# A change to a kernel

A Trainium2 kernel in raw Bass. Each change is traced through the code before it is run; then its result is given, and at the end why.

## The inputs

From the reference program:

~~~python
kernel_name = 'mk_adj_preln_d4_adj_r2_c0e44f'
~~~

The reference program's inputs, by name, type and shape:

~~~text
x: float32 [8, 1024, 128]
adj: float32 [8, 1024, 1024]
L0_gnn_epsilon: float32 []
L0_gnn_W1: float32 [128, 512]
L0_gnn_b1: float32 [512]
L0_gnn_rms_weight: float32 [512]
L0_gnn_W2: float32 [512, 128]
L0_gnn_b2: float32 [128]
L1_gnn_W: float32 [128, 128]
L1_gnn_conv_w: float32 [4]
L1_gnn_conv_b: float32 [1]
L2_gnn_w_se: float32 [3, 128]
L2_gnn_b_se: float32 [3]
L2_gnn_conv1_w: float32 [128, 128, 1]
L2_gnn_bn1_g: float32 [128]
L2_gnn_bn1_b: float32 [128]
L2_gnn_bn1_m: float32 [128]
L2_gnn_bn1_v: float32 [128]
L2_gnn_conv2_w: float32 [128, 128, 17]
L2_gnn_bn2_g: float32 [128]
L2_gnn_bn2_b: float32 [128]
L2_gnn_bn2_m: float32 [128]
L2_gnn_bn2_v: float32 [128]
L2_gnn_w_msg: float32 [128, 128]
L2_gnn_b_msg: float32 [128]
L2_gnn_w_ih: float32 [384, 256]
L2_gnn_b_ih: float32 [384]
L2_gnn_w_hh: float32 [384, 128]
L2_gnn_b_hh: float32 [384]
L3_gnn_W1: float32 [128, 128]
L3_gnn_W2: float32 [128, 128]
L3_gnn_w3: float32 [256, 1]
~~~

## The kernel

This version passes the check below. Parts that the changes do not touch are left out, as marked.

~~~python
from contextlib import ExitStack
import concourse.bass as bass
from concourse import mybir
ALU = mybir.AluOpType
ACT = mybir.ActivationFunctionType
F32 = mybir.dt.float32
F32R = mybir.dt.float32r
BF16 = mybir.dt.bfloat16
P = 128
B, N, D, H = 8, 1024, 128, 512
NB = N // P
HALF = N // 2
HB = NB // 2
HC = H // P
# ... lines 15 to 19 left out
W_MLP1, W_MLP2, W_HOP, W_CONV1, W_CONV2 = 0, HC, 2 * HC, 2 * HC + 1, 2 * HC + 2
# ... lines 21 to 27 left out
COLS = dict(b1=(0, HC), rms=(4, HC), b2=(8, 1), bn1=(9, 4), bn2=(13, 4), bih=(17, 3), bhh=(20, 3),
# ... lines 29 to 33 left out
        self.sem, self.per = ctx.enter_context(nc.semaphore(name)), per
    def at(self, b, n):
        return self.sem, b * self.per + n
def order():
    p = [("p_load",)] + [("p_ln", 0, t) for t in range(3)] + [("p_h0t", t) for t in range(2)]
    for k in range(NB + 1):
        p += [("p_adj", k)] if k < NB else []
        p += [("p_prod0", k - 1)] if k > 0 else []
    p += [("p_deg",)] + [("p_agg", t) for t in range(3)]
    z = [[("p_z", f, c) for c in range(HC)] for f in range(2)]
    rms = [[("p_rms", f, t) for t in range(3)] for f in range(2)]
    silu = [[("p_silu", f, t) for t in range(9)] for f in range(2)]
    p += z[0] + rms[0] + silu[0][:3] + z[1][:2] + silu[0][3:6] + z[1][2:] + silu[0][6:] + rms[1] + silu[1]
# ... lines 47 to 63 stand in the diff
                q += [("q_edge", s // 2 - 1, v) for v in (4, 5)]
# ... lines 65 to 71 stand in the diff
        while n < len(p) and places[n] <= m:
            out.append(p[n])
            n += 1
        out += q[m:m + 1]
    return out
BODY = beside(P_STEPS, Q_STEPS, [round(n * len(Q_STEPS) / len(P_STEPS)) for n in range(len(P_STEPS))]) + P_LAST
def build(nc, x, adj, adj_t, wpack, l3pack, cpack, cols, out):
    ctx = ExitStack()
    with ctx:
        base = (nc.sbuf_base + 63) // 64 * 64
        top = [base]
        def room(nbytes):
# ... lines 84 to 86 left out
        def tile(name, shape, dt, at=None):
            n = 4 if dt in (F32, F32R) else 2
            for s in shape[1:]:
                n *= s
            return nc.alloc_sbuf_tensor_at(name, shape, dt, offset=room(n) if at is None else at)
# ... lines 92 to 106 left out
        row_in = tile("row_in", [P, 2, N], F32)
# ... lines 108 to 110 left out
        at = room(KB4)
        hrow = tile("hrow", [P, N], F32, at)
        th = tile("th", [P, 2, HALF], F32, at)
        at = room(KB4)
        ta = tile("ta", [P, N], F32, at)
        sqt = tile("sqt", [P, HALF], F32, at + 4 * HALF)
        at = room(HC * HALF * 4)
        zb = tile("zb", [P, HC, HALF], F32, at)
# ... lines 119 to 121 left out
        at = room(KB4)
        s_hi = tile("s_hi", [P, 2, HALF], F32R, at)
        s_lo = tile("s_lo", [P, 2, HALF], F32R)
# ... lines 125 to 128 left out
        at = room(2 * KB4)
# ... lines 130 to 134 left out
        at = room(4 * WIDE * 2 + 2 * KB4)
# ... lines 136 to 144 left out
        a_lo = tile("a_lo", [P, 3, HALF], F32R, at3)
# ... lines 146 to 149 left out
        at = room(KB4)
        t1 = tile("t1", [P, N], F32, at)
        urep = tile("urep", [P, N], F32, at)
        at = room(2 * KB4 + 2 * HALF * 4)
        hq = tile("hq", [P, N], F32, at)
        tmp1 = tile("tmp1", [P, N], F32, at)
        tmp2 = tile("tmp2", [P, N], F32, at + KB4)
        a_f = tile("a_f", [P, 3, HALF], F32, at)
        a_hi = tile("a_hi", [P, 3, HALF], F32R, at + 12 * HALF)
        gate = tile("gate", [P, 3, HALF], F32, at)
        pre = tile("pre", [P, 2, N], F32, at)
        ot = tile("ot", [P, HALF], F32, at + 2 * KB4)
        stat = [tile(f"stat{s}", [P, NB, 6], F32) for s in "pq"]
        mv = [tile(f"mv{s}", [P, NB, 2], F32) for s in "pq"]
        ve = [tile(f"ve{s}", [P, NB], F32) for s in "pq"]
        rstd = [tile(f"rstd{s}", [P, NB], F32) for s in "pq"]
        ve4 = tile("ve4", [P, HB], F32)
# ... lines 167 to 173 stand in the diff
        psum3 = tile("psum3", [P, NB], F32)
        rinv = tile("rinv", [P, NB], F32)
        carrier = tile("carrier", [P, 2], F32)
        nc_left = nc.sbuf_usable_end - top[0]
        assert nc_left >= 0, nc_left
        ident, ones = const[:, C_ID, :], const[:, C_ONE, :]
        def psum(name):
            return ctx.enter_context(nc.psum_tensor(name, [P, 2, HALF], F32))
        acc_p, tr_p, acc_q, tr_q = psum("acc_p"), psum("tr_p"), psum("acc_q"), psum("tr_q")
        def flat(t):
            return t[:, :, :].rearrange("p f n -> p (f n)")
        def blocks(t):
# ... lines 186 to 198 left out
        S = {}
        def sig(name, per=1):
            S[name] = Signal(ctx, nc, name, per)
            return S[name]
# ... lines 203 to 206 left out
        row_got = [sig(f"row_got{s}", 16 * NB) for s in range(2)]
        out_sent = sig("out_sent", 16)
        LN = [dict(stats=sig(f"ln{i}_stats"), mean=sig(f"ln{i}_mean"), var=sig(f"ln{i}_var"),
                   rstd=sig(f"ln{i}_rstd"), scaled=sig(f"ln{i}_scaled"), h=sig(f"ln{i}_h")) for i in range(4)]
# ... lines 211 to 216 left out
        z_done = sig("z_done", 2 * HC); zb_ok = sig("zb_ok", 2 * HC); sq_ok = sig("sq_ok", 2 * HC)
        sq_added = sig("sq_added", 2 * (HC - 1))
        ms_done = sig("ms_done", 2); ms_read = sig("ms_read", 2); r4_ok = sig("r4_ok", 2); diag_ok = sig("diag_ok", 2)
        rep_done = sig("rep_done", 2); u_ok = sig("u_ok", 2 * HC); th_ok = sig("th_ok", 2 * HC)
        silu_ok = sig("silu_ok", 2 * HC); s_hi_ok = sig("s_hi_ok", 2 * HC); s_lo_ok = sig("s_lo_ok", 2 * HC)
        w2_done = sig("w2_done", 2 * HC); y0_ok = sig("y0_ok", 2)
        y0_turned = sig("y0_turned"); x1_ok = sig("x1_ok")
        hop_copied = sig("hop_copied", 2 * HOPS); hop_turned = sig("hop_turned", 2 * HOPS)
        hop_scaled = sig("hop_scaled", 2 * HOPS); hop_ok = sig("hop_ok", 2 * HOPS)
        yt_turned = sig("yt_turned"); l1_done = sig("l1_done"); l1_biased = sig("l1_biased"); l1_leaky = sig("l1_leaky")
        rdeg_ok = sig("rdeg_ok"); x2_ok = sig("x2_ok")
        ht_turned = sig("ht_turned", 2); ht32_ok = sig("ht32_ok"); ht_hi_ok = sig("ht_hi_ok", 2); ht_lo_ok = sig("ht_lo_ok", 2)
        s_done = sig("s_done"); s_ok = sig("s_ok"); ss_ok = sig("ss_ok"); ss_hi_ok = sig("ss_hi_ok"); ss_lo_ok = sig("ss_lo_ok")
        rl_done = sig("rl_done"); r32_ok = sig("r32_ok"); l32_ok = sig("l32_ok"); r_hi_ok = sig("r_hi_ok"); l_hi_ok = sig("l_hi_ok")
# ... lines 231 to 237 stand in the diff
        gate_done = sig("gate_done", 2); gate_th = sig("gate_th", 2); gate_r = sig("gate_r", 2); gate_n_in = sig("gate_n_in", 2)
# ... lines 239 to 245 stand in the diff
        block = ctx.enter_context(nc.Block())
        def walk(eng, steps):
            def go(names, bp, bq):
                for name, *args in names:
                    if name in steps:
                        steps[name](bp if name[0] == "p" else bq, *args)
            go(P_STEPS + P_LAST, 0, None)
            with eng.Fori(1, B) as i:
                go(BODY, i, i - 1)
            go(Q_STEPS, None, B - 1)
        @block.sync
        def _(sp):
# ... lines 258 to 264 left out
            def p_adj(b, k):
# ... lines 266 to 268 left out
            def q_ker(b, u):
                if u % 2 == 1 or u >= 2 * NB:
                    return
                m = u // 2
                if m >= 2:
                    sp.wait_ge(*a_m_ok.at(b, 2 * (m - 1)))
                else:
                    sp.wait_ge(*x2_ok.at(b, 1))
                sp.dma_start(row_in[:, m % 2, :], adj_t[b, m * P:(m + 1) * P, :]).then_inc(row_got[m % 2].sem, 16)
            def q_att(b, i, t):
                if t != 0:
                    return
                if i >= 2:
                    sp.wait_ge(*mask_ok.at(b, i - 1))
                else:
                    sp.wait_ge(*a_m_ok.at(b, 2 * (NB - 1 + i)))
                sp.dma_start(row_in[:, i % 2, :], adj[b, i * P:(i + 1) * P, :]).then_inc(row_got[i % 2].sem, 16)
# ... lines 286 to 289 left out
            walk(sp, dict(p_load=p_load, p_adj=p_adj, q_ker=q_ker, q_att=q_att, q_edge=q_edge))
            sp.wait_ge(*out_sent.at(B, 0))
        @block.gpsimd
        def _(pool):
# ... lines 294 to 297 left out
            def ln(b, i, t):
# ... lines 299 to 303 left out
            def p_adj(b, k):
                pool.wait_ge(*adj_got[k % 2].at(b, 16 * (k // 2 + 1)))
                if k == 1:
                    pool.wait_ge(*x2_ok.at(b, 0))
                    pool.tensor_tensor(dacc[:, :], adj_in[:, 0, :], adj_in[:, 1, :], ALU.add).then_inc(deg_added.sem, 2)
                if k > 1:
                    pool.wait_ge(*deg_added.at(b, k))
                    pool.tensor_tensor(dacc[:, :], dacc[:, :], adj_in[:, k % 2, :], ALU.add).then_inc(deg_added.sem, 1)
            def p_z(b, f, c):
                if c > 0:
                    pool.wait_ge(*sq_ok.at(b, HC * f + c + 1))
                    pool.tensor_tensor(sqsum[:, :], sqsum[:, :], sqt[:, :], ALU.add).then_inc(sq_added.sem, 1)
            def p_rms(b, f, t):
# ... lines 317 to 328 stand in the diff
            act.activation(w_hi[:, 0:NW_IN, :], stage_w[:, :, :], ACT.Copy).then_inc(w_hi_ok.sem, 1)
            act.activation(pat[:, :, :], const[:, C_PL:C_PR + 1, :], ACT.Copy).then_inc(set_act.sem, 1)
            def ln(b, i, t):
                h = hrow if i < 2 else hq
                if t == 1:
                    act.wait_ge(*LN[i]["scaled"].at(b, 1))
                    act.activation(h[:, :], h[:, :], ACT.Relu).then_inc(LN[i]["h"].sem, 1)
                    if i != 2:
                        act.wait_ge(*LN[i]["h"].at(b, 1))
                    if i == 0:
                        act.activation(y_hi[:, :], h[:, :], ACT.Copy).then_inc(y_hi_ok.sem, 1)
                    if i == 1:
                        act.activation(y_hi[:, :], h[:, :], ACT.Identity, scale=c_("hop", HOPS)).then_inc(y_hi_ok.sem, 1)
                    if i == 3:
                        act.activation(g_hi[:, :], h[:, :], ACT.Copy).then_inc(h3_hi_ok.sem, 1)
            def p_adj(b, k):
# ... lines 345 to 349 left out
            def p_h0t(b, t):
                if t == 1:
                    act.wait_ge(*h0_turned.at(b, 1))
                    act.activation(ta[:, :], flat(tr_p), ACT.Identity, scale=c_("eps")).then_inc(eh_ok.sem, 1)
# ... lines 354 to 357 left out
            def p_z(b, f, c):
                act.wait_ge(*z_done.at(b, HC * f + c + 1))
# ... lines 360 to 364 left out
                act.activation(zb[:, c, :], tr_p[:, c % 2, :], ACT.Identity, bias=c_("b1", c)).then_inc(zb_ok.sem, 1)
                if c > 1:
                    act.wait_ge(*sq_added.at(b, (HC - 1) * f + c - 1))
                dst = sqsum[:, :] if c == 0 else sqt[:, :]
                act.activation(dst, tr_p[:, c % 2, :], ACT.Square, bias=c_("b1", c)).then_inc(sq_ok.sem, 1)
            def p_silu(b, f, t):
                if t in (0, 4):
                    for c in (t // 2, t // 2 + 1):
                        act.wait_ge(*u_ok.at(b, HC * f + c + 1))
                        if HC * f + c >= 2:
                            act.wait_ge(*s_lo_ok.at(b, HC * f + c - 1))
                        act.activation(th[:, c % 2, :], zb[:, c, :], ACT.Tanh).then_inc(th_ok.sem, 1)
                if t in (2, 6):
                    for c in ((t - 2) // 2, (t - 2) // 2 + 1):
                        act.wait_ge(*silu_ok.at(b, HC * f + c + 1))
                        if HC * f + c >= 2:
                            act.wait_ge(*w2_done.at(b, HC * f + c - 1))
                        act.activation(s_hi[:, c % 2, :], th[:, c % 2, :], ACT.Copy).then_inc(s_hi_ok.sem, 1)
                if t == 8:
                    act.wait_ge(*w2_done.at(b, HC * (f + 1)))
                    act.activation(ta[:, fs(f)], acc_p[:, 1, :], ACT.Identity, bias=c_("b2")).then_inc(y0_ok.sem, 1)
# ... lines 386 to 395 left out
            def p_out(b, t):
                if t == 1:
                    act.wait_ge(*l1_done.at(b, 1))
                    act.activation(tg[:, :], flat(acc_p), ACT.Identity, bias=c_("hop_b")).then_inc(l1_biased.sem, 1)
# ... lines 400 to 405 left out
            def q_s(b, t):
                if t == 1:
                    act.wait_ge(*s_done.at(b, 1))
                    act.activation(tmp1[:, :], flat(acc_q), ACT.Square, bias=c_("bse")).then_inc(ss_ok.sem, 1)
                    act.activation(t1[:, :], flat(acc_q), ACT.Identity, bias=c_("bse")).then_inc(s_ok.sem, 1)
                    act.wait_ge(*ss_ok.at(b, 1))
                    act.activation(ss_hi[:, :], tmp1[:, :], ACT.Copy).then_inc(ss_hi_ok.sem, 1)
                if t == 5:
                    act.wait_ge(*r32_ok.at(b, 1))
                    act.activation(ker_r[:, :], tmp1[:, :], ACT.Copy).then_inc(r_hi_ok.sem, 1)
                    act.wait_ge(*l32_ok.at(b, 1))
                    act.activation(ker_l[:, :], tmp2[:, :], ACT.Copy).then_inc(l_hi_ok.sem, 1)
            def q_msg(b, t):
                if t == 2:
                    act.wait_ge(*msg_b.at(b, 1))
                    act.activation(g_hi[:, :], t1[:, :], ACT.Relu).then_inc(msg_hi_ok.sem, 1)
            def q_ker(b, s):
# ... lines 423 to 429 stand in the diff
                    act.wait_ge(*a_m_ok.at(b, u + 1))
                    if u >= 3:
                        act.wait_ge(*ker_done.at(b, u - 2))
                    act.activation(a_hi[:, u % 3, :], a_f[:, u % 3, :], ACT.Copy).then_inc(a_hi_ok.sem, 1)
            def q_nmp(b, t):
                if t == 0:
                    act.wait_ge(*ker_done.at(b, 2 * NB))
                    act.activation(nmp_hi[:, :], flat(acc_q), ACT.Copy).then_inc(nmp_hi_ok.sem, 1)
            def q_conv1(b, t):
                if t == 1:
                    act.wait_ge(*c1_done.at(b, 1))
                    act.activation(t1[:, :], flat(tr_q), ACT.Relu, bias=x_(X_B1), scale=x_(X_SC1)).then_inc(c1_f_ok.sem, 1)
# ... lines 442 to 449 left out
            def q_gru(b, f, t):
                if t == 1:
                    act.wait_ge(*gate_done.at(b, f + 1))
                    if f == 1:
                        act.wait_ge(*gru_ok.at(b, 1))
                    act.activation(gate[:, 0, :], tr_q[:, 0, :], ACT.Tanh, bias=x_(X_BR), scale=0.5)
                    act.activation(gate[:, 2, :], acc_q[:, 1, :], ACT.Identity, bias=x_(X_BHN), scale=0.5)
                    act.activation(gate[:, 1, :], tr_q[:, 1, :], ACT.Tanh, bias=x_(X_BZ), scale=0.5).then_inc(gate_th.sem, 1)
                if t == 3:
                    act.wait_ge(*gate_n_in.at(b, f + 1))
                    act.activation(gate[:, 2, :], gate[:, 2, :], ACT.Tanh, bias=c_("bih", 2)).then_inc(gate_n.sem, 1)
            def q_rep(b, t):
                if t == 1:
                    act.wait_ge(*rep_s_done.at(b, 1))
                    act.activation(urep[:, :], flat(tr_q), ACT.Copy).then_inc(rep_s_ok.sem, 1)
# ... lines 465 to 473 stand in the diff
            def q_edge(b, q, v):
                if v < 4:
                    n = 4 * q + v
                    act.wait_ge(*p_turned.at(b, n + 1))
                    if n >= 2:
                        act.wait_ge(*edge_done.at(b, n - 1))
                    act.activation(pt_hi[:, n % 2, :], tr_q[:, n % 2, :], ACT.Copy).then_inc(pt_hi_ok.sem, 1)
                if v == 4:
                    act.wait_ge(*edge_done.at(b, 4 * (q + 1)))
                    if q == 3:
                        act.wait_ge(*ot_turned.at(b, 1))
                    act.activation(ot[:, :], acc_q[:, q // 2, :], ACT.Copy).then_inc(ot_ok.sem, 1)
            walk(act, dict(p_ln=ln, p_adj=p_adj, p_h0t=p_h0t, p_agg=p_agg, p_z=p_z, p_silu=p_silu,
                           p_hop=p_hop, p_out=p_out, q_ln=ln, q_ht=q_ht, q_s=q_s,
                           q_msg=q_msg, q_ker=q_ker, q_nmp=q_nmp, q_conv1=q_conv1, q_xc=q_xc, q_gru=q_gru,
                           q_rep=q_rep, q_att=q_att, q_edge=q_edge))
        @block.vector
        def _(dve):
# ... lines 492 to 498 left out
            dve.tensor_scalar(colx[:, X_V:X_V + 1], col[:, bn[1] + 3:bn[1] + 4], BN_EPS, None, ALU.add)
            dve.tensor_scalar(colx[:, X_V + 1:X_V + 2], col[:, bn[2] + 3:bn[2] + 4], BN_EPS, None, ALU.add).then_inc(bn_v.sem, 1)
            dve.wait_ge(bn_r.sem, 1)
            for n, (sc, sh) in {1: (X_SC1, X_B1), 2: (X_SC2, X_B2)}.items():
                g = bn[n]
                then(dve.tensor_tensor(x_(sc), col[:, g:g + 1], colx[:, X_V + 1 + n:X_V + 2 + n], ALU.mult))
                then(dve.tensor_tensor(x_(sh), col[:, g + 2:g + 3], x_(sc), ALU.mult))
                then(dve.tensor_tensor(x_(sh), col[:, g + 1:g + 2], x_(sh), ALU.subtract))
            for g, at in ((0, X_BR), (1, X_BZ)):
                then(dve.tensor_tensor(x_(at), c_("bih", g), c_("bhh", g), ALU.add))
                then(dve.tensor_scalar(x_(at), x_(at), 0.5, None, ALU.mult))
            then(dve.tensor_scalar(x_(X_BHN), c_("bhh", 2), 0.5, None, ALU.mult))
            then(dve.tensor_scalar(colx[:, X_RMS:X_RMS + HC], col[:, COLS["rms"][0]:COLS["rms"][0] + HC], 0.5, None, ALU.mult))
# ... lines 512 to 515 left out
            for n in range(2):
                then(dve.tensor_tensor_reduce(out=stage_v[:, 0, :], in0=stage_l3[:, n, :], in1=stage_l3[:, 2 + n, :],
                                              scale=1.0, scalar=0.0, op0=ALU.mult, op1=ALU.add,
                                              accum_out=colx[:, X_V + n:X_V + n + 1]))
                then(dve.tensor_scalar(stage_v[:, 1, :], ones, x_(X_V + n), None, ALU.mult))
                then(dve.tensor_copy(w_hi[:, NW_IN + n, :], stage_v[:, 1, :]))
                then(dve.tensor_tensor(w_lo[:, NW_IN + n, :], stage_v[:, 1, :], w_hi[:, NW_IN + n, :], ALU.subtract))
            dve.wait_ge(w_hi_ok.sem, 1)
            dve.tensor_tensor(w_lo[:, 0:NW_IN, :], stage_w[:, :, :], w_hi[:, 0:NW_IN, :], ALU.subtract).then_inc(w_ok.sem, 1)
            def ln(b, i, t):
                g, s = i // 2, LN[i]
                src, dst = (xp, hrow) if i < 2 else (xq, hq)
                if t == 0:
# ... lines 529 to 538 left out
                    dve.tensor_scalar(ve[g][:, :], mv[g][:, :, 1], LN_EPS, None, ALU.add).then_inc(s["var"].sem, 1)
                if t == 1:
                    dve.wait_ge(*s["rstd"].at(b, 1))
                    for j in range(NB):
                        last = dve.tensor_scalar(dst[:, ks(j)], src[:, j, :], mv[g][:, j, 0:1], rstd[g][:, j:j + 1],
                                                 ALU.subtract, ALU.mult)
                    last.then_inc(s["scaled"].sem, 1)
                if t == 2 and i == 0:
                    dve.wait_ge(*y_hi_ok.at(b, Y_H0))
                    dve.tensor_tensor(y_lo[:, :], hrow[:, :], y_hi[:, :], ALU.subtract).then_inc(y_lo_ok.sem, 1)
                if t == 2 and i == 1:
                    dve.wait_ge(*y_hi_ok.at(b, Y_W3H))
                    dve.scalar_tensor_tensor(y_lo[:, :], hrow[:, :], c_("hop", HOPS), y_hi[:, :],
                                             ALU.mult, ALU.subtract).then_inc(y_lo_ok.sem, 1)
                if t == 2 and i == 3:
                    dve.wait_ge(*h3_hi_ok.at(b, 1))
                    dve.tensor_tensor(g_lo[:, :], hq[:, :], g_hi[:, :], ALU.subtract).then_inc(h3_lo_ok.sem, 1)
            def p_adj(b, k):
                dve.wait_ge(*adj_hi_ok.at(b, k + 1))
                dve.tensor_tensor(adj_lo[:, k, :], adj_in[:, k % 2, :], adj_hi[:, k, :], ALU.subtract).then_inc(adj_lo_ok.sem, 1)
            def p_deg(b):
                dve.wait_ge(*deg_summed.at(b, 1))
                dve.tensor_scalar(dg[:, 0, :], tr_p[:, 0, 0:NB], 1.0, None, ALU.mult).then_inc(deg_ch.sem, 1)
                dve.wait_ge(*deg_ch.at(b, 1))
                dve.tensor_scalar(dg[:, 1, :], dg[:, 0, :], DEG_EPS, None, ALU.add)
# ... lines 564 to 566 left out
                dve.tensor_tensor(dg[:, 4, :], dg[:, 0, :], dg[:, 3, :], ALU.mult).then_inc(deg_ch.sem, 1)
                dve.wait_ge(*deg_ch.at(b, 3))
                dve.tensor_scalar(dg[:, 3, :], dg[:, 3, :], -1.0, 1.0, ALU.mult, ALU.add).then_inc(deg_ch.sem, 1)
                dve.wait_ge(*deg_ch.at(b, 4))
                dve.tensor_tensor(dg[:, 4, :], dg[:, 4, :], dg[:, 3, :], ALU.add).then_inc(deg_ch.sem, 1)
                dve.wait_ge(*deg_ch.at(b, 5))
                dve.reciprocal(dg[:, 5, :], dg[:, 4, :]).then_inc(deg_ch.sem, 1)
            def p_agg(b, t):
                if t == 0:
                    dve.wait_ge(*eh_ok.at(b, 1))
                    for f in range(2):
                        dve.wait_ge(*prod_done.at(b, f + 1))
                        dve.tensor_tensor(ta[:, fs(f)], acc_p[:, f, :], ta[:, fs(f)], ALU.add).then_inc(agg_ok.sem, 1)
                if t == 2:
                    dve.wait_ge(*y_hi_ok.at(b, Y_AGG))
                    dve.tensor_tensor(y_lo[:, :], ta[:, :], y_hi[:, :], ALU.subtract).then_inc(y_lo_ok.sem, 1)
            def p_rms(b, f, t):
                if t == 0:
                    dve.wait_ge(*ms_done.at(b, f + 1))
                    dve.tensor_scalar(ve4[:, :], tr_p[:, 0, 0:HB], 1.0 / H, RMS_EPS, ALU.mult, ALU.add).then_inc(ms_read.sem, 1)
                if t == 1:
                    dve.wait_ge(*r4_ok.at(b, f + 1))
                    shape = [P, HB, P]
                    dve.tensor_tensor(sqsum[:, :].rearrange("p (j c) -> p j c", c=P), const[:, C_ID:C_ID + 1, :].to_broadcast(shape),
                                      r4[:, :].unsqueeze(2).to_broadcast(shape), ALU.mult).then_inc(diag_ok.sem, 1)
                if t == 2:
                    dve.wait_ge(*rep_done.at(b, f + 1))
                    dve.wait_ge(*zb_ok.at(b, HC * (f + 1)))
                    for c in range(HC):
                        dve.scalar_tensor_tensor(zb[:, c, :], zb[:, c, :], x_(X_RMS + c), acc_p[:, 0, :],
                                                 ALU.mult, ALU.mult).then_inc(u_ok.sem, 1)
            def p_silu(b, f, t):
                if t in (1, 5):
                    for c in ((t - 1) // 2, (t - 1) // 2 + 1):
# ... lines 601 to 610 stand in the diff
                    dve.tensor_tensor(xp[:, :, :], xp[:, :, :], blocks(tr_p), ALU.add).then_inc(x1_ok.sem, 1)
            def p_hop(b, h, t):
                if t == 2:
                    for f in range(2):
                        n = 2 * (h - 1) + f + 1
                        dve.wait_ge(*hop_turned.at(b, n))
                        shape = [P, HB, P]
                        dve.tensor_tensor(tg[:, fs(f)].rearrange("p (j c) -> p j c", c=P),
                                          tr_p[:, f, :].rearrange("p (j c) -> p j c", c=P),
                                          dg[:, 2, f * HB:(f + 1) * HB].unsqueeze(2).to_broadcast(shape), ALU.mult).then_inc(hop_scaled.sem, 1)
                    for f in range(2):
                        n = 2 * (h - 1) + f + 1
                        dve.wait_ge(*hop_scaled.at(b, n))
                        dve.scalar_tensor_tensor(tg[:, fs(f)], hrow[:, fs(f)], c_("hop", HOPS - h), tg[:, fs(f)],
                                                 ALU.mult, ALU.add).then_inc(hop_ok.sem, 1)
                if t == 4 and h < HOPS:
                    dve.wait_ge(*y_hi_ok.at(b, Y_W3H + h))
                    dve.tensor_tensor(y_lo[:, :], tg[:, :], y_hi[:, :], ALU.subtract).then_inc(y_lo_ok.sem, 1)
                if t == 5 and h == HOPS:
                    dve.wait_ge(*y_hi_ok.at(b, Y_T))
                    dve.tensor_tensor(y_lo[:, :], flat(tr_p), y_hi[:, :], ALU.subtract).then_inc(y_lo_ok.sem, 1)
            def p_out(b, t):
                if t == 2:
                    dve.wait_ge(*l1_biased.at(b, 1))
                    dve.scalar_tensor_tensor(tg[:, :], tg[:, :], 0.2, tg[:, :], ALU.mult, ALU.max).then_inc(l1_leaky.sem, 1)
                if t == 3:
                    dve.wait_ge(*deg_ch.at(b, 6))
                    dve.wait_ge(*out_sent.at(b, 0))
                    dve.tensor_copy(rdeg[:, :], dg[:, 5, :]).then_inc(rdeg_ok.sem, 1)
                    dve.wait_ge(*l1_leaky.at(b, 1))
                    dve.tensor_tensor(xq[:, :, :], xp[:, :, :], blocks(tg), ALU.add).then_inc(x2_ok.sem, 1)
            def q_ht(b, n, t):
                if t == 2:
# ... lines 644 to 646 left out
                    dve.tensor_tensor(ht_lo[:, :], ht32[:, :] if n == 0 else flat(tr_q), ht_hi[:, :], ALU.subtract).then_inc(ht_lo_ok.sem, 1)
            def q_s(b, t):
                if t == 2:
                    dve.wait_ge(*ss_hi_ok.at(b, 1))
                    dve.tensor_tensor(ss_lo[:, :], tmp1[:, :], ss_hi[:, :], ALU.subtract).then_inc(ss_lo_ok.sem, 1)
                if t == 4:
                    dve.wait_ge(*rl_done.at(b, 1))
                    dve.wait_ge(*ss_lo_ok.at(b, 1))
                    dve.tensor_tensor(tmp1[:, :], t1[:, :], flat(tr_q), ALU.add).then_inc(r32_ok.sem, 1)
                    dve.scalar_tensor_tensor(tmp2[:, :], t1[:, :], 2.0, flat(acc_q), ALU.mult, ALU.add).then_inc(l32_ok.sem, 1)
                if t == 6:
                    dve.wait_ge(*r_hi_ok.at(b, 1))
                    for a in (32, 96):
                        dve.tensor_tensor(ker_r[a:a + 32, :], tmp1[a:a + 32, :], ker_r[a:a + 32, :], ALU.subtract)
                    dve.wait_ge(*l_hi_ok.at(b, 1))
                    dve.tensor_tensor(ker_l[64:128, :], tmp2[64:128, :], ker_l[64:128, :], ALU.subtract).then_inc(rl_ok.sem, 1)
            def q_msg(b, t):
                if t == 1:
                    dve.wait_ge(*msg_done.at(b, 1))
                    dve.tensor_tensor(blocks(t1), blocks(acc_q), const[:, C_MSG:C_MSG + 1, :].to_broadcast([P, NB, P]),
                                      ALU.add).then_inc(msg_b.sem, 1)
                if t == 3:
                    dve.wait_ge(*msg_hi_ok.at(b, 1))
                    dve.scalar_tensor_tensor(g_lo[:, :], t1[:, :], 0.0, g_hi[:, :], ALU.max, ALU.subtract).then_inc(msg_lo_ok.sem, 1)
            def q_ker(b, s):
                if s < 2 * NB:
                    m = s // 2
                    if s % 2 == 0:
                        dve.wait_ge(*row_got[m % 2].at(b, 16 * (m // 2 + 1)))
# ... lines 676 to 684 stand in the diff
                    dve.tensor_tensor(nmp_lo[:, :], flat(acc_q), nmp_hi[:, :], ALU.subtract).then_inc(nmp_lo_ok.sem, 1)
            def q_conv1(b, t):
                if t == 2:
                    dve.wait_ge(*c1_hi_ok.at(b, 1))
                    dve.tensor_tensor(c1_lo[:, PAD:PAD + N], t1[:, :], c1_hi[:, PAD:PAD + N], ALU.subtract).then_inc(c1_lo_ok.sem, 1)
            def q_xc(b, f, t):
                if t == 0:
                    if f == 0:
                        dve.wait_ge(*c1_lo_ok.at(b, 1))
                    dve.wait_ge(*c2_done.at(b, f + 1))
                    dve.scalar_tensor_tensor(t1[:, fs(f)], acc_q[:, f, :], x_(X_SC2), ht32[:, fs(f)],
                                             ALU.mult, ALU.add).then_inc(xc_sum.sem, 1)
                if t == 2:
                    dve.wait_ge(*xc_hi_ok.at(b, f + 1))
                    dve.tensor_tensor(g_lo[:, fs(f)], t1[:, fs(f)], g_hi[:, fs(f)], ALU.subtract).then_inc(xc_lo_ok.sem, 1)
            def q_gru(b, f, t):
                if t == 2:
                    dve.wait_ge(*gate_th.at(b, f + 1))
                    dve.scalar_tensor_tensor(gate[:, 2, :], gate[:, 0, :], 1.0, gate[:, 2, :], ALU.add, ALU.mult).then_inc(gate_r.sem, 1)
                    dve.wait_ge(*gate_r.at(b, f + 1))
                    dve.tensor_tensor(gate[:, 2, :], acc_q[:, 0, :], gate[:, 2, :], ALU.add).then_inc(gate_n_in.sem, 1)
                if t == 4:
                    dve.wait_ge(*gate_d.at(b, f + 1))
                    dve.scalar_tensor_tensor(gate[:, 1, :], gate[:, 1, :], 1.0, gate[:, 0, :], ALU.add, ALU.mult).then_inc(gate_zd.sem, 1)
                    dve.wait_ge(*gate_zd.at(b, f + 1))
                    dve.scalar_tensor_tensor(t1[:, fs(f)], gate[:, 1, :], 0.5, gate[:, 2, :], ALU.mult, ALU.add).then_inc(gru_ok.sem, 1)
            def q_x3(b, t):
                if t == 1:
                    dve.wait_ge(*gru_turned.at(b, 1))
# ... lines 714 to 742 stand in the diff
                                             scalar=-3e38, op0=ALU.add, op1=ALU.max, accum_out=amax[:, i:i + 1]).then_inc(att_ok.sem, 1)
                    dve.wait_ge(*att_ok.at(b, i + 1))
                    dve.tensor_scalar(nmax[:, i:i + 1], amax[:, i:i + 1], -1.0, None, ALU.mult).then_inc(nmax_ok.sem, 1)
            def q_edge(b, q, v):
                f = q // 2
                if v < 4:
                    n = 4 * q + v
                    dve.wait_ge(*pt_hi_ok.at(b, n + 1))
                    dve.tensor_tensor(pt_lo[:, n % 2, :], tr_q[:, n % 2, :], pt_hi[:, n % 2, :], ALU.subtract).then_inc(pt_lo_ok.sem, 1)
                if v == 4:
                    dve.wait_ge(*prow_ok.at(b, HB * (f + 1)))
                    dve.reciprocal(rinv[:, f * HB:(f + 1) * HB], psum3[:, f * HB:(f + 1) * HB]).then_inc(rinv_ok.sem, 1)
                if v == 5:
                    dve.wait_ge(*rinv_ok.at(b, f + 1))
                    dve.wait_ge(*ot_turned.at(b, f + 1))
                    for j in range(HB):
                        n = f * HB + j
                        last = dve.scalar_tensor_tensor(xq[:, n, :], tr_q[:, 0, ks(j)], rinv[:, n:n + 1], xq[:, n, :], ALU.mult, ALU.add)
                    last.then_inc(out_ok.sem, 1)
            walk(dve, dict(p_ln=ln, p_adj=p_adj, p_deg=p_deg, p_agg=p_agg, p_rms=p_rms, p_silu=p_silu, p_x1=p_x1,
                           p_hop=p_hop, p_out=p_out, q_ln=ln, q_ht=q_ht, q_s=q_s, q_msg=q_msg,
                           q_ker=q_ker, q_nmp=q_nmp, q_conv1=q_conv1, q_xc=q_xc, q_gru=q_gru, q_x3=q_x3,
                           q_att=q_att, q_edge=q_edge))
        @block.tensor
        def _(pe):
# ... lines 768 to 801 left out
            def p_prod(b, h, f):
                if f == 0:
                    pe.wait_ge(*y_lo_ok.at(b, Y_W3H + h - 1))
                if h == 1:
                    pe.wait_ge(*(u_ok.at(b, 2 * HC) if f == 0 else y0_ok.at(b, 2)))
# ... lines 807 to 812 left out
            def p_z(b, f, c):
# ... lines 814 to 818 left out
                if HC * f + c >= 2:
                    pe.wait_ge(*sq_ok.at(b, HC * f + c - 1))
                weight(tr_p[:, c % 2, :], W_MLP1 + c, y_hi[:, fs(f)], y_lo[:, fs(f)]).then_inc(z_done.sem, 1)
            def p_rms(b, f, t):
                if t == 0:
                    pe.wait_ge(*sq_added.at(b, (HC - 1) * (f + 1)))
# ... lines 825 to 827 left out
                if t == 1:
                    pe.wait_ge(*diag_ok.at(b, f + 1))
                    pe.wait_ge(*(agg_ok.at(b, 2) if f == 0 else u_ok.at(b, HC)))
                    pe.matmul(acc_p[:, 0, :], ones, sqsum[:, :], start=True, stop=True).then_inc(rep_done.sem, 1)
            def p_silu(b, f, t):
                if t in (3, 7):
                    for c in ((t - 3) // 2, (t - 3) // 2 + 1):
                        if f == 1 and c == 0:
                            pe.wait_ge(*y0_ok.at(b, 1))
                        pe.wait_ge(*s_lo_ok.at(b, HC * f + c + 1))
                        weight(acc_p[:, 1, :], W_MLP2 + c, s_hi[:, c % 2, :], s_lo[:, c % 2, :], c == 0, c == HC - 1).then_inc(w2_done.sem, 1)
# ... lines 839 to 855 left out
            def p_out(b, t):
# ... lines 857 to 884 left out
            def q_msg(b, t):
                if t == 0:
                    pe.wait_ge(*l32_ok.at(b, 1))
                    for j in range(NB):
                        last = three(acc_q[:, j // HB, ks(j % HB)], ht_hi[:, ks(j)], ht_lo[:, ks(j)],
                                     w_hi[:, W_MSG, :], w_lo[:, W_MSG, :], True, True)
                    last.then_inc(msg_done.sem, 1)
            def q_ker(b, s):
                if s < 2 * NB:
                    if s == 0:
                        pe.wait_ge(*rl_ok.at(b, 1))
# ... lines 896 to 907 stand in the diff
                if t == 0:
                    pe.wait_ge(*a_f_ok.at(b, 2 * NB))
                    for f in range(2):
                        last = weight(tr_q[:, f, :], W_CONV1, ht_hi[:, fs(f)], ht_lo[:, fs(f)])
                    last.then_inc(c1_done.sem, 1)
            def q_conv2(b, f, part):
                if f == 0 and part == 0:
                    pe.wait_ge(*c1_lo_ok.at(b, 1))
                    pe.wait_ge(*nmp_lo_ok.at(b, 1))
                for t in TAP_PARTS[part]:
                    at = f * HALF + t
# ... lines 919 to 921 left out
            def q_gru(b, f, t):
# ... lines 923 to 950 left out
            def q_edge(b, q, v):
# ... lines 952 to 959 left out
                if v == 0:
                    pe.wait_ge(*prow_ok.at(b, 2 * (q + 1)))
                    if q == 0:
                        pe.wait_ge(*rep_s_ok.at(b, 2))
# ... lines 964 to 984 left out
            walk(pe, dict(p_h0t=p_h0t, p_prod0=p_prod0, p_deg=p_deg, p_prod=p_prod, p_z=p_z, p_rms=p_rms, p_silu=p_silu,
                          p_x1=p_x1, p_hop=p_hop, p_out=p_out, q_ht=q_ht, q_s=q_s, q_msg=q_msg, q_ker=q_ker,
                          q_conv1=q_conv1, q_conv2=q_conv2, q_gru=q_gru, q_x3=q_x3, q_rep=q_rep, q_edge=q_edge))
def kernel(**inputs):
# ... lines 989 to 993 left out
    mats = [a["L0_gnn_W1"][:, c * P:(c + 1) * P] for c in range(HC)]
    mats += [a["L0_gnn_W2"][c * P:(c + 1) * P, :] for c in range(HC)]
# ... lines 996 to 1020 left out
    columns = [a["L0_gnn_b1"].reshape(HC, P), a["L0_gnn_rms_weight"].reshape(HC, P), a["L0_gnn_b2"][None]]
# ... lines 1022 to 1027 left out
    arrays = dict(x=a["x"], adj=a["adj"], adj_t=a["adj"].transpose(0, 2, 1), wpack=wpack, l3pack=l3pack,
# ... lines 1029 to 1036 left out
~~~

## The check

Each version is built for the chip and then run in the instruction-level simulator with its race detector on. The run must end, and the outputs must be finite and agree with the reference within bounds. A version can fail by a data race, a semaphore race, a deadlock, NaN or inf, wrong values, a read of memory that it has not written, or a refusal by the build. The simulator fills memory that was never written with NaN and refuses most reads of bytes that still belong to an earlier tile.

## Change 1, to the kernel above

~~~diff
--- before.py
+++ after.py
@@ -47,17 +47,18 @@
     p += [("p_x1", t) for t in range(2)] + [("p_ln", 1, t) for t in range(3)]
     for h in range(1, HOPS + 1):
         p += [("p_prod", h, 0), ("p_hop", h, 0), ("p_prod", h, 1)] + [("p_hop", h, t) for t in range(1, 6)]
+    p += [("p_out", t) for t in range(3)]
     q = [("q_ln", 2, t) for t in range(2)] + [("q_ht", 0, t) for t in range(3)] + [("q_s", t) for t in range(7)]
-    q += [("q_msg", t) for t in range(4)] + [("q_ker", u) for u in range(2 * NB + 2)]
+    q += [("q_msg", t) for t in range(4)] + [("q_ker", u) for u in range(2 * NB + 3)]
     q += [("q_nmp", t) for t in range(2)] + [("q_conv1", t) for t in range(3)]
     for f in range(2):
         q += [("q_conv2", f, t) for t in range(len(TAP_PARTS))] + [("q_xc", f, t) for t in range(3)]
     q += [("q_gru", f, t) for f in range(2) for t in range(5)] + [("q_x3", t) for t in range(2)]
     q += [("q_ln", 3, t) for t in range(3)] + [("q_ht", 1, t) for t in range(3)] + [("q_rep", t) for t in range(2)]
     for s in range(NB + 2):
-        for t in (2, 1, 0):
-            if 0 <= s - t < NB:
-                q.append(("q_att", s - t, t))
+        for t, back in ((3, 2), (1, 1), (2, 1), (0, 0)):
+            if 0 <= s - back < NB:
+                q.append(("q_att", s - back, t))
         if s >= 3 and s % 2 == 1:
             q += [("q_edge", s // 2 - 1, v) for v in range(4)]
             if s % 4 == 1:
@@ -65,7 +66,7 @@
     return p, q
 TAP_PARTS = [range(0, 3), range(3, 6), range(6, 9), range(9, 12), range(12, 15), range(15, TAPS)]
 P_STEPS, Q_STEPS = order()
-P_LAST = [("p_out", t) for t in range(4)]
+P_LAST = [("p_out", 3)]
 def beside(p, q, places):
     out, n = [], 0
     for m in range(len(q) + 1):
@@ -167,7 +168,6 @@
         r4 = tile("r4", [P, HB], F32)
         dg = tile("dg", [P, 6, NB], F32)
         rdeg = tile("rdeg", [P, NB], F32)
-        s2raw = tile("s2raw", [P, NB], F32)
         s2 = tile("s2", [P, NB], F32)
         amax = tile("amax", [P, NB], F32)
         nmax = tile("nmax", [P, NB], F32)
@@ -231,7 +231,7 @@
         rl_ok = sig("rl_ok")
         msg_done = sig("msg_done"); msg_b = sig("msg_b"); msg_hi_ok = sig("msg_hi_ok"); msg_lo_ok = sig("msg_lo_ok")
         dist_done = sig("dist_done", 2 * NB); a_f_ok = sig("a_f_ok", 2 * NB); a_m_ok = sig("a_m_ok", 2 * NB); a_hi_ok = sig("a_hi_ok", 2 * NB)
-        a_lo_ok = sig("a_lo_ok", 2 * NB); ker_done = sig("ker_done", 2 * NB)
+        a_lo_ok = [sig(f"a_lo_ok{s}", NB) for s in range(2)]; ker_done = sig("ker_done", 2 * NB)
         nmp_hi_ok = sig("nmp_hi_ok"); nmp_lo_ok = sig("nmp_lo_ok")
         c1_done = sig("c1_done"); c1_f_ok = sig("c1_f_ok"); c1_hi_ok = sig("c1_hi_ok"); c1_lo_ok = sig("c1_lo_ok")
         c2_done = sig("c2_done", 2); xc_sum = sig("xc_sum", 2); xc_ok = sig("xc_ok", 2); xc_hi_ok = sig("xc_hi_ok", 2); xc_lo_ok = sig("xc_lo_ok", 2)
@@ -239,7 +239,7 @@
         gate_n = sig("gate_n", 2); gate_d = sig("gate_d", 2); gate_zd = sig("gate_zd", 2); gru_ok = sig("gru_ok", 2)
         gru_turned = sig("gru_turned"); x3_ok = sig("x3_ok"); h3_hi_ok = sig("h3_hi_ok"); h3_lo_ok = sig("h3_lo_ok")
         rep_s_done = sig("rep_s_done"); rep_s_ok = sig("rep_s_ok", 2)
-        s2_raw_ok = sig("s2_raw_ok", NB); s2_ok = sig("s2_ok", NB); pre_ok = sig("pre_ok", NB); leaky_ok = sig("leaky_ok", NB)
+        s2_prod_ok = sig("s2_prod_ok", NB); s2_ok = sig("s2_ok", NB); pre_ok = sig("pre_ok", NB); leaky_ok = sig("leaky_ok", NB)
         alpha_ok = sig("alpha_ok", NB); mask_ok = sig("mask_ok", NB); att_ok = sig("att_ok", NB); nmax_ok = sig("nmax_ok", NB); prow_ok = sig("prow_ok", NB)
         p_turned = sig("p_turned", 2 * NB); pt_hi_ok = sig("pt_hi_ok", 2 * NB); pt_lo_ok = sig("pt_lo_ok", 2 * NB); edge_done = sig("edge_done", 2 * NB)
         ot_ok = sig("ot_ok", 2); ot_turned = sig("ot_turned", 2); rinv_ok = sig("rinv_ok", 2); out_ok = sig("out_ok", 2)
@@ -317,12 +317,33 @@
                 if t == 0:
                     pool.wait_ge(*ms_read.at(b, f + 1))
                     pool.tensor_tensor(r4[:, :], ve4[:, :], halves[:, 0:HB], ALU.pow).then_inc(r4_ok.sem, 1)
+            def p_silu(b, f, t):
+                if t in (3, 7):
+                    for c in ((t - 3) // 2, (t - 3) // 2 + 1):
+                        pool.wait_ge(*s_hi_ok.at(b, HC * f + c + 1))
+                        pool.tensor_tensor(s_lo[:, c % 2, :], th[:, c % 2, :], s_hi[:, c % 2, :], ALU.subtract).then_inc(s_lo_ok.sem, 1)
+            def q_ker(b, s):
+                u = s - 1
+                if 0 < u < 2 * NB and u % 2 == 1:
+                    pool.wait_ge(*a_hi_ok.at(b, u + 1))
+                    pool.tensor_tensor(a_lo[:, u % 3, :], a_f[:, u % 3, :], a_hi[:, u % 3, :], ALU.subtract).then_inc(a_lo_ok[1].sem, 1)
+            def q_att(b, i, t):
+                if t != 0:
+                    return
+                s = i % 2
+                pool.wait_ge(*row_got[s].at(b, 16 * (NB // 2 + i // 2 + 1)))
+                if i == 0:
+                    pool.wait_ge(*rep_s_ok.at(b, 1))
+                if i >= 2:
+                    pool.wait_ge(*prow_ok.at(b, i - 1))
+                pool.tensor_tensor(pre[:, s, :], row_in[:, s, :], urep[:, :], ALU.mult).then_inc(s2_prod_ok.sem, 1)
             def q_gru(b, f, t):
                 if t != 3:
                     return
                 pool.wait_ge(*gate_n.at(b, f + 1))
                 pool.tensor_tensor(gate[:, 0, :], ht32[:, fs(f)], gate[:, 2, :], ALU.subtract).then_inc(gate_d.sem, 1)
-            walk(pool, dict(p_ln=ln, q_ln=ln, p_adj=p_adj, p_z=p_z, p_rms=p_rms, q_gru=q_gru))
+            walk(pool, dict(p_ln=ln, q_ln=ln, p_adj=p_adj, p_z=p_z, p_rms=p_rms, p_silu=p_silu,
+                            q_ker=q_ker, q_gru=q_gru, q_att=q_att))
         @block.scalar
         def _(act):
             act.wait_ge(setup_in.sem, 64)
@@ -423,7 +444,7 @@
                 if s < 2 * NB:
                     act.wait_ge(*dist_done.at(b, s + 1))
                     if s >= 3:
-                        act.wait_ge(*a_lo_ok.at(b, s - 2))
+                        act.wait_ge(*a_lo_ok[(s - 3) % 2].at(b, (s - 3) // 2 + 1))
                     act.activation(a_f[:, s % 3, :], tr_q[:, s % 2, :], ACT.Exp).then_inc(a_f_ok.sem, 1)
                 u = s - 1
                 if 0 <= u < 2 * NB:
@@ -465,9 +486,15 @@
                     act.activation(s1rep[:, :], flat(acc_q), ACT.Copy).then_inc(rep_s_ok.sem, 1)
             def q_att(b, i, t):
                 if t == 1:
+                    act.wait_ge(*s2_prod_ok.at(b, i + 1))
+                    if i == 0:
+                        act.wait_ge(*rdeg_ok.at(b, 1))
+                    act.activation(pre[:, i % 2, :], pre[:, i % 2, :], ACT.Identity, scale=rdeg[:, i:i + 1],
+                                   accum_out=s2[:, i:i + 1]).then_inc(s2_ok.sem, 1)
+                if t == 2:
                     act.wait_ge(*leaky_ok.at(b, i + 1))
                     act.activation(pre[:, i % 2, :], pre[:, i % 2, :], ACT.Exp).then_inc(alpha_ok.sem, 1)
-                if t == 2:
+                if t == 3:
                     act.wait_ge(*nmax_ok.at(b, i + 1))
                     act.activation(prow[i % 4][:, :], pre[:, i % 2, :], ACT.Exp, bias=nmax[:, i:i + 1],
                                    accum_out=psum3[:, i:i + 1]).then_inc(prow_ok.sem, 1)
@@ -601,10 +628,6 @@
                         dve.wait_ge(*th_ok.at(b, HC * f + c + 1))
                         dve.scalar_tensor_tensor(th[:, c % 2, :], th[:, c % 2, :], 1.0, zb[:, c, :],
                                                  ALU.add, ALU.mult).then_inc(silu_ok.sem, 1)
-                if t in (3, 7):
-                    for c in ((t - 3) // 2, (t - 3) // 2 + 1):
-                        dve.wait_ge(*s_hi_ok.at(b, HC * f + c + 1))
-                        dve.tensor_tensor(s_lo[:, c % 2, :], th[:, c % 2, :], s_hi[:, c % 2, :], ALU.subtract).then_inc(s_lo_ok.sem, 1)
             def p_x1(b, t):
                 if t == 1:
                     dve.wait_ge(*y0_turned.at(b, 1))
@@ -676,9 +699,9 @@
                     dve.wait_ge(*a_f_ok.at(b, s + 1))
                     dve.tensor_tensor(a_f[:, s % 3, :], a_f[:, s % 3, :], row_in[:, m % 2, fs(s % 2)], ALU.mult).then_inc(a_m_ok.sem, 1)
                 u = s - 1
-                if 0 <= u < 2 * NB:
+                if 0 <= u < 2 * NB and u % 2 == 0:
                     dve.wait_ge(*a_hi_ok.at(b, u + 1))
-                    dve.tensor_tensor(a_lo[:, u % 3, :], a_f[:, u % 3, :], a_hi[:, u % 3, :], ALU.subtract).then_inc(a_lo_ok.sem, 1)
+                    dve.tensor_tensor(a_lo[:, u % 3, :], a_f[:, u % 3, :], a_hi[:, u % 3, :], ALU.subtract).then_inc(a_lo_ok[0].sem, 1)
             def q_nmp(b, t):
                 if t == 1:
                     dve.wait_ge(*nmp_hi_ok.at(b, 1))
@@ -714,29 +737,21 @@
                     dve.tensor_tensor(xq[:, :, :], xq[:, :, :], blocks(tr_q), ALU.add).then_inc(x3_ok.sem, 1)
             def q_att(b, i, t):
                 s = i % 2
-                if t == 0:
-                    dve.wait_ge(*row_got[s].at(b, 16 * (NB // 2 + i // 2 + 1)))
-                    if i == 0:
-                        dve.wait_ge(*rep_s_ok.at(b, 2))
-                        dve.wait_ge(*rdeg_ok.at(b, 1))
-                    if i >= 2:
-                        dve.wait_ge(*prow_ok.at(b, i - 1))
-                    dve.tensor_tensor_reduce(out=pre[:, s, :], in0=row_in[:, s, :], in1=urep[:, :], scale=1.0, scalar=0.0,
-                                             op0=ALU.mult, op1=ALU.add, accum_out=s2raw[:, i:i + 1]).then_inc(s2_raw_ok.sem, 1)
-                    dve.wait_ge(*s2_raw_ok.at(b, i + 1))
-                    dve.tensor_tensor(s2[:, i:i + 1], s2raw[:, i:i + 1], rdeg[:, i:i + 1], ALU.mult).then_inc(s2_ok.sem, 1)
-                if t == 1:
+                if t == 2:
                     if i >= 4:
                         dve.wait_ge(*p_turned.at(b, 4 * (i // 2 - 1)))
                     elif i == 0:
                         dve.wait_ge(*gate_done.at(b, 2))
+                    dve.wait_ge(*row_got[s].at(b, 16 * (NB // 2 + i // 2 + 1)))
                     dve.tensor_scalar(prow[i % 4][:, :], row_in[:, s, :], 0.0, NEG_INF, ALU.is_le, ALU.mult)
                     dve.wait_ge(*s2_ok.at(b, i + 1))
+                    if i == 0:
+                        dve.wait_ge(*rep_s_ok.at(b, 2))
                     dve.scalar_tensor_tensor(pre[:, s, :], s1rep[:, :], s2[:, i:i + 1], row_in[:, s, :],
                                              ALU.add, ALU.mult).then_inc(mask_ok.sem, 1)
                     dve.wait_ge(*mask_ok.at(b, i + 1))
                     dve.scalar_tensor_tensor(pre[:, s, :], pre[:, s, :], 0.2, pre[:, s, :], ALU.mult, ALU.max).then_inc(leaky_ok.sem, 1)
-                if t == 2:
+                if t == 3:
                     dve.wait_ge(*alpha_ok.at(b, i + 1))
                     dve.memset(carrier[:, 1:2], 0.0)
                     dve.tensor_tensor_reduce(out=pre[:, s, :], in0=pre[:, s, :], in1=prow[i % 4][:, :], scale=1.0,
@@ -896,12 +911,12 @@
                     if s >= 2:
                         pe.wait_ge(*a_f_ok.at(b, s - 1))
                     pe.matmul(tr_q[:, s % 2, :], ker_l[:, ks(s // 2)], ker_r[:, fs(s % 2)], start=True, stop=True).then_inc(dist_done.sem, 1)
-                u = s - 2
+                u = s - 3
                 if u >= 0:
                     m, f = u // 2, u % 2
                     if u == 0:
                         pe.wait_ge(*msg_lo_ok.at(b, 1))
-                    pe.wait_ge(*a_lo_ok.at(b, u + 1))
+                    pe.wait_ge(*a_lo_ok[u % 2].at(b, u // 2 + 1))
                     three(acc_q[:, f, :], g_hi[:, ks(m)], g_lo[:, ks(m)], a_hi[:, u % 3, :], a_lo[:, u % 3, :],
                           m == 0, m == NB - 1).then_inc(ker_done.sem, 1)
             def q_conv1(b, t):
~~~

### Trace

**1. The diff, hunk by hunk.**
- order(): `p_out` 0–2 move into P_STEPS; `q_ker` gets one more step (19); `q_att` has four stages, in trip order (3, back 2), (1, back 1), (2, back 1), (0, back 0).
- P_LAST: only `("p_out", 3)` remains.
- Tile `s2raw` goes.
- `a_lo_ok` becomes two signals of NB each; `s2_raw_ok` becomes `s2_prod_ok`.
- Pool gains `p_silu` (writes s_lo), `q_ker` (a_lo for odd u) and `q_att` (pre = row_in * urep).
- ACT: the a_f guard uses the split signal; a new stage 1 scales pre by rdeg with accum_out s2; the two exps are renumbered.
- DVE: loses s_lo, odd a_lo and the tensor_tensor_reduce; its waits move.
- PE: ker matmuls at u = s - 3, waiting on the split signal.

**2. p_out moved.** Stage 1 is `act.activation(tg[:, :], flat(acc_p), ...)` behind l1_done; stage 2 is the leaky on tg behind l1_biased. Both stay after the last p_hop in P order, and P_STEPS were already run beside Q, with p_hop writing tg there. PE's stage 0 is left out. Stage 3 still waits `out_sent.at(b, 0)`, value 16b, before writing rdeg and xq, so batch b-1 has been sent. Could ACT, the new reader of rdeg, still be reading b-1's? Its reads feed s2, then mask, prow and the output, all complete before that send. ACT itself waits `rdeg_ok.at(b, 1)` at i = 0. Ordered both ways.

**3. s_lo on Pool.** Write: `pool.tensor_tensor(s_lo[:, c % 2, :], th..., s_hi..., ALU.subtract)` after `s_hi_ok.at(b, HC * f + c + 1)`.
- n = 0, 1: ACT made s_hi at t = 2, after DVE's silu_ok, so both inputs are finished.
- n = 2: ACT's s_hi copy first waited `w2_done.at(b, 1)`, so PE is done with s_lo[0]. Pool inherits that through s_hi_ok.
- n = 7: s_hi waited w2_done 6, freeing slot 1 from n = 5.

Can ACT overwrite th under Pool's read? Tanh for n waits `s_lo_ok.at(b, n - 1)`, which is completion of n - 2. And hrow, sharing th's bytes? ln 1 writes it on DVE, previously the reader's own queue. Now the chain is s_lo_ok, w2_done, y0_ok, y0_turned, x1_ok; the PE middle is left out, but `dve.wait_ge(*y0_turned.at(b, 1))` stands before ln 1. That holds.

**4. Operand rules on Pool.** All new Pool operands (th, s_hi, s_lo, a_f, a_hi, a_lo, row_in, urep, pre) are SBUF tiles. The Trainium skill's PSUM page bars GpSimd from PSUM, and none is touched. The outputs s_lo and a_lo stay F32R, written under their own dtype, as DVE did. Whether the builder treats a Pool F32R write differently, the Trainium skill does not say; this remains a small uncertainty.

**5. q_ker ring.** Per u: Exp at step u, multiply at u, a_hi and a_lo at u + 1, matmul at u + 3.
- s = 3: ACT waits `a_lo_ok[0]` at 1, which is u = 0. s = 4: `a_lo_ok[1]` at 1, u = 1 from Pool. s = 15: `a_lo_ok[0]` at 7, u = 12, the seventh even one.
- PE s = 3: u = 0 waits `a_lo_ok[0]` at 1. s = 18: u = 15 waits `a_lo_ok[1]` at 8.
- Pool runs u = 1, 3, ..., 15, eight increments; DVE runs 0, ..., 14, eight. Per = NB = 8 agrees, and each signal has one incrementing engine.

Does the later matmul break the three-slot ring? a_hi for u = 3 at step 4 waits `ker_done.at(b, 1)`; PE issues u = 0 at step 3. It is earlier, so no cycle. Both writers of a_lo take a_hi_ok after that wait, so slot u % 3 is free. Pool and DVE use different slots for neighbouring u. Bytes that a_lo may share with earlier DVE data: a_hi_ok follows a_m_ok from DVE, so the Pool write comes later. SP and ACT guard their extra step by 2 * NB. Nothing breaks here.

**6. q_att Pool stage.** Pool writes pre[:, s] after row_got, rep_s_ok 1 at i = 0, and `prow_ok.at(b, i - 1)` for i >= 2.
- rep_s_ok 1 is the urep copy, the first of the pair on ACT.
- i = 2: prow_ok 1 means ACT's last read of pre[0] for i = 0 is over.
- i = 7: prow_ok 6 is i = 5, the same slot 1.

For i = 0, 1, pre lies over hq, tmp and gate. DVE's last hq read is h3_lo, before its ht_lo on the same queue; the PE wait lines of q_rep are left out, but rep needs ht_lo. gate's readers precede gru_ok and x3. The old code wrote the same bytes behind the same rep signal.

row_in reuse: SP waits `mask_ok.at(b, i - 1)`. Mask i - 2 follows s2_ok, ACT's scale and s2_prod_ok, so Pool's read is finished. urep shares t1: the next batch's q_s on ACT comes after ACT has waited s2_prod_ok 8.

**7. ACT stage 1 and DVE stage 2.** ACT scales pre in place behind s2_prod_ok, with accum_out on s2; the per-partition scale and accum_out forms both already occur (`c_("eps")`, psum3). The sum of rdeg * row * u equals the former rdeg * sum up to rounding. DVE overwrites pre only after `s2_ok.at(b, i + 1)`, so write after write is ordered.

Removed DVE waits: row_got moved into stage 2 before the mask; rep_s_ok 2 now stands before the s1rep read; prow_ok i - 1 moved to Pool and reaches DVE through s2_ok; rdeg_ok is on ACT.

One difference: prow[0] is written before rep_s_ok 2. Is anything in its bytes still in use? DVE has passed gate_done 2 and its own ht_lo, which follows h3's turning. Only the q_rep operands and results are newer; s1rep and urep live beside prow. prow's address lines are left out, so an alias with ht_hi or ht_lo cannot be excluded by print; the explicit gate_done wait names the needed guard.

**8. Order and deadlock.** Trip s: ACT stage 3 of s - 2 waits nmax from DVE's stage 3, which waits alpha from trip s - 1. Stage 1 of s - 1 waits Pool's trip s - 1. Stage 2 waits leaky from DVE, which waits s2_ok from the stage just before. Pool's stage 0 of s waits prow s - 2, issued earlier in trip s. First edge at s = 3 needs prow 0 and 1; i = 1's stage 3 is in that trip, ahead of it. prow reuse at i = 4 needs p_turned 4, from the edge of s = 3. All waits point backwards in one common step order.

**9. Weighing.** No fault is found. The riskiest new access is Pool's write of pre over hq and gate; `pool.wait_ge(*rep_s_ok.at(b, 1))` closes it, with `prow_ok.at(b, i - 1)` for reuse. Residual doubt: the early prow[0] write with unseen addresses, and F32R on Pool. The forecast is a pass.

Verdict before the run: it passes the check (chance of passing: 85 in 100).

### Result

The version passed the check.

## Why change 1 passed

A near version failed with a data race:

~~~text
RaceCondition: Single-core race (core 0)
READ(row_in_62) without proper synchronization with prior op WRITE(row_in_62) that updates row_got0 to 80, but this READ only waited on row_got0 >= 64. The prior op is SDMA packets on HWDGE queue of SP (qSPDynamicHW) engines 0,1,2,3,4,5,6,7,8,9,10,11,12,13,14,15 (#30 on engine 0).
[cut]
~~~

From that version to this one:

~~~diff
--- before.py
+++ after.py
@@ -50,5 +50,5 @@
     p += [("p_out", t) for t in range(3)]
     q = [("q_ln", 2, t) for t in range(2)] + [("q_ht", 0, t) for t in range(3)] + [("q_s", t) for t in range(7)]
-    q += [("q_msg", t) for t in range(4)] + [("q_ker", u) for u in range(2 * NB + 2)]
+    q += [("q_msg", t) for t in range(4)] + [("q_ker", u) for u in range(2 * NB + 3)]
     q += [("q_nmp", t) for t in range(2)] + [("q_conv1", t) for t in range(3)]
     for f in range(2):
@@ -743,4 +743,5 @@
                     elif i == 0:
                         dve.wait_ge(*gate_done.at(b, 2))
+                    dve.wait_ge(*row_got[s].at(b, 16 * (NB // 2 + i // 2 + 1)))
                     dve.tensor_scalar(prow[i % 4][:, :], row_in[:, s, :], 0.0, NEG_INF, ALU.is_le, ALU.mult)
                     dve.wait_ge(*s2_ok.at(b, i + 1))
@@ -911,5 +912,5 @@
                         pe.wait_ge(*a_f_ok.at(b, s - 1))
                     pe.matmul(tr_q[:, s % 2, :], ker_l[:, ks(s // 2)], ker_r[:, fs(s % 2)], start=True, stop=True).then_inc(dist_done.sem, 1)
-                u = s - 2
+                u = s - 3
                 if u >= 0:
                     m, f = u // 2, u % 2
~~~

The place most easily broken is the first instruction of DVE's `q_att` stage 2. The multiply that reads `row_in` moved to Pool and took a `row_got` wait with it. DVE still reads the same row by `dve.tensor_scalar(prow[i % 4][:, :], row_in[:, s, :], 0.0, NEG_INF, ALU.is_le, ALU.mult)`, which stands before `s2_ok`, so Pool's wait cannot reach it in time. The line that keeps it right is `dve.wait_ge(*row_got[s].at(b, 16 * (NB // 2 + i // 2 + 1)))`, just ahead of that read.

The near version lacks this line. For b = 0, i = 0 the needed value is 16 * (4 + 0 + 1) = 80. DVE's last wait on that slot was in `q_ker` at m = 6, 16 * (3 + 1) = 64. The message prints exactly these: updates to 80, waited on 64. The printed text names the READ by buffer, not by instruction; that it is the mask line follows from the code, since Pool's read waits for 80 itself and DVE's other `q_att` read of the row stands behind `s2_ok`. The other two differing hunks, the extra `q_ker` step and PE's `u = s - 3`, touch neither `row_in` nor `row_got`. In the kernel before the change, stage 0's `row_got` wait preceded all three `q_att` reads of the row on DVE.

The rule comes from the message and from the Trainium skill's DMA page: landed data is known only once the full semaphore count has arrived.

The trace in hindsight. The forecast was right. Step 7 decided it: it listed DVE's removed waits and noted "row_got moved into stage 2 before the mask".

Step 6 holds one false support: "The old code wrote the same bytes behind the same rep signal". The old DVE line waited `rep_s_ok.at(b, 2)`; Pool waits `rep_s_ok.at(b, 1)`, so the new guard is weaker. The other reasons in that step carry the point.

Steps 2, 3, 6 and 7 rested partly on left-out lines. The pass settles, for the simulator, the doubts about an F32R write from Pool and about the early write of `prow[0]`; it settles nothing about the chip.

To carry over. When the first reader of a DMA-loaded buffer moves to another engine, list each read left on the old engine. Check that a wait for the full DMA count, direct or passed on by another semaphore, stands before the earliest of them.
